# A change to a kernel

A Trainium2 kernel in raw Bass. Each change is traced through the code before it is run; then its result is given, and at the end why.

## The inputs

From the reference program:

~~~python
kernel_name = 'mk_adj_resnorm_d4_adj_256_89f9fb'
~~~

The reference program's inputs, by name, type and shape:

~~~text
x: float32 [16, 1024, 256]
adj: float32 [16, 1024, 1024]
L0_gnn_W_q: float32 [256, 256]
L0_gnn_W_k: float32 [256, 256]
L0_gnn_W_v: float32 [256, 256]
L0_gnn_W_e: float32 [8, 1]
L0_gnn_W_o: float32 [256, 256]
L1_gnn_gamma: float32 [256]
L1_gnn_beta: float32 [256]
L1_gnn_W_self: float32 [256, 256]
L1_gnn_W_neigh: float32 [256, 256]
L2_gnn_W_rel: float32 [256, 256]
L2_gnn_b_rel: float32 [256]
L2_gnn_W_root: float32 [256, 256]
L2_gnn_ln_gamma: float32 [256]
L2_gnn_ln_beta: float32 [256]
L3_gnn_eps: float32 [1]
L3_gnn_W1: float32 [256, 512]
L3_gnn_b1: float32 [512]
L3_gnn_W2: float32 [512, 256]
L3_gnn_b2: float32 [256]
~~~

## The kernel

This version passes the check below. Parts that the changes do not touch are left out, as marked.

~~~python
from contextlib import ExitStack
import concourse.bass as bass
from concourse import mybir
F32 = mybir.dt.float32
F32R = mybir.dt.float32r
BF16 = mybir.dt.bfloat16
I32 = mybir.dt.int32
ALU = mybir.AluOpType
ACT = mybir.ActivationFunctionType
AX = mybir.AxisListType
P = 128
LN_EPS = 1e-5
MASKED = -1e30
WE_FLOOR = 1e-12
KB = 1024
class Tally:
    def __init__(self, sem, per_batch, base=0):
        self.sem, self.per_batch, self.base = sem, per_batch, base
    def at(self, b, count):
        return b * self.per_batch + (self.base + count)
def gnn_stack_kernel(nc: bass.Bass, x, adj, W_qT, W_kT, W_vT, W_e, W_oT, L1_gamma, L1_beta, L1_W_self, L1_W_neigh,
                     L2_W_rel, L2_b_rel, L2_W_root, L2_gamma, L2_beta, L3_eps, L3_W1, L3_b1, L3_W2, L3_b2, out):
    B, N, D = x.shape
    H = W_e.shape[0]
    HD = D // H
    HID = L3_W1.shape[1]
    NT = N // P
    CT = D // P
    KT = HID // P
    HALF = 512
    NH = N // HALF
    TPH = HALF // P
    NP = NT // 2
    G = P // HD
    HG = H // G
    UNITS = NT * H
    GROUPS = UNITS // G
    ROW_SLOTS = 7
    DMA_HEADS = (2, 6)
    POOL_HEADS = H - len(DMA_HEADS)
    PT_SLOTS = 6
    AV_STEPS = ((0, 4), (4, 8))
    EARLY_ADJ = 3
    LAG = 2
    AV_LAG = LAG + G + 1
    OUT_LAG = AV_LAG + len(AV_STEPS)
    TURNS = UNITS + LAG + EARLY_ADJ
    SCALE = float(HD) ** -0.5
    TERMS = 3
    STACK = TERMS * G * 16
# ... lines 51 to 55 left out
    with ctx:
        place = [(nc.sbuf_base + 63) // 64 * 64]
        def at(name, offset, shape, dt):
            return nc.alloc_sbuf_tensor_at(name, shape, dt, offset=offset).ap()
        def sb(name, shape, dt=F32):
            size = 2 if dt == BF16 else 4
            for n in shape[1:]:
                size *= n
            offset = place[0]
            place[0] += (size + 63) // 64 * 64
            return at(name, offset, shape, dt)
        wq = sb("wq", [P, CT, D])
        wk = sb("wk", [P, CT, D])
        wv = sb("wv", [P, CT, D])
        wo = sb("wo", [P, CT, D])
        w_ns = sb("w_ns", [P, CT, 2, D])
        w_rel = sb("w_rel", [P, CT, D])
        w_root = sb("w_root", [P, CT, D])
        w1_hi = sb("w1_hi", [P, CT, HID], F32R)
        w1_lo = sb("w1_lo", [P, CT, HID], F32R)
        w2 = sb("w2", [P, KT, D])
        brel_bc = sb("brel_bc", [P, D])
        b2_bc = sb("b2_bc", [P, D])
        we_bc = sb("we_bc", [P, H])
        we_neg = sb("we_neg", [P, H])
        q_scale = sb("q_scale", [P, CT])
        side = sb("side", [P, H], I32)
        one_eps = sb("one_eps", [P, 1])
        gam = [sb(f"gam{i}", [P, CT]) for i in range(2)]
        bet = [sb(f"bet{i}", [P, CT]) for i in range(2)]
        b1 = sb("b1", [P, KT])
# ... lines 87 to 131 left out
        oT = at("oT", m + 60 * KB, [P, CT, N], F32)
        res = at("res", m, [P, NT, D], F32)
        cur = at("cur", m + 8 * KB, [P, NT, D], F32)
        xn = at("xn", m + 16 * KB, [P, NT, D], F32)
        xT = at("xT", m + 16 * KB, [P, CT, N], F32)
        nT = at("nT", m + 24 * KB, [P, CT, N], F32)
        hT_hi = at("hT_hi", m + 24 * KB, [P, CT, N], F32R)
        hT_lo = at("hT_lo", m, [P, CT, N], F32R)
        w1_raw = at("w1_raw", m, [P, CT, HID], F32)
        we_ge, we_sign, we_abs, we_floor, we_safe, we_inv, we_below = [at(f"we_step{i}", m + 8 * KB + 64 * i, [P, H], F32)
                                                                       for i in range(7)]
        eps_bc = at("eps_bc", m + 9 * KB, [P, 1], F32)
        y_out = [at("y_out0", m + 64 * KB, [P, TPH, D], F32), at("y_out1", m + 60 * KB, [P, TPH, D], F32)]
        z_hi = at("z_hi", m + 32 * KB, [P, NT, D], F32R)
        z_lo = at("z_lo", m + 40 * KB, [P, NT, D], F32R)
        pre = at("pre", m + 48 * KB, [P, NT, D], F32)
        soft = at("soft", m + 56 * KB, [P, NT, D], F32)
        x2d = at("x2d", m + 56 * KB, [P, NT, D], F32)
        uT = at("uT", m + 48 * KB, [P, KT, N], F32)
        def late_bank(k):
            return bank[(6, 4, 5, 7)[k % 4]]
        psum = ctx.enter_context(nc.psum_tensor("psum", [P, 8, HALF], F32))
        bank = [psum[:, i, :] for i in range(8)]
        def score_bank(n, half):
            return bank[2 * (n % 2) + half]
        def pT_bank(k):
            return bank[4 + k % 3]
        out_ps = bank[7][:, 0:P]
        rinv_ps = bank[7][:, P:2 * P]
        def score_pair(n):
            return psum[:, 2 * (n % 2):2 * (n % 2) + 2, :].rearrange("p a j -> p (a j)")
        def sem(name):
            return ctx.enter_context(nc.semaphore(name))
        def tally(name, per_batch, base=0):
            return Tally(sem(name), per_batch, base)
        MOVERS = "ADADADAD"
        def pool_rows(n):
            return n // H * POOL_HEADS + sum(h not in DMA_HEADS for h in range(n % H))
        def moves(who, k):
            return k // len(MOVERS) * MOVERS.count(who) + MOVERS[:k % len(MOVERS)].count(who)
        def moved_by(who, k):
            return MOVERS[k % len(MOVERS)] == who
        WEIGHT_DMAS = 15
        CONSTS = 4
        we_in = sem("we_in")
        we_steps = sem("we_steps")
        q_scaled = sem("q_scaled")
        projections_in = sem("projections_in")
        weights_in = sem("weights_in")
        consts = sem("consts")
        pool_passed = sem("pool_passed")
        dve_passed = sem("dve_passed")
        sp_passed = sem("sp_passed")
        w1_hi_done = sem("w1_hi_done")
        w1_lo_done = sem("w1_lo_done")
        ident_zero = sem("ident_zero")
        ident_done = sem("ident_done")
        x_in = tally("x_in", 32)
        adj_in = [tally(f"adj_in{i}", 16) for i in range(NP)]
        q_stacked = [tally(f"q_stacked{i}", 2 * STACK) for i in range(2)]
        k_stacked = tally("k_stacked", NH * STACK)
        out_stored = tally("out_stored", 32, base=32)
        xT_ps = tally("xT_ps", 4)
        xT_act = tally("xT_act", 2)
# ... lines 196 to 245 left out
        conv_b = tally("conv_b", NP)
        x2d_done = tally("x2d_done", NT)
        shift_steps = [tally(f"shift_steps{i}", 2 * NH) for i in range(2)]
        doubled = tally("doubled", 2 * NH)
        b2_added = tally("b2_added", NT)
        h_ps = tally("h_ps", 4)
        h_hi = tally("h_hi", 4)
        h_lo = tally("h_lo", 4)
        u_ps = tally("u_ps", KT * NH)
        u_act = tally("u_act", KT * NH // 2)
        u_dve = tally("u_dve", KT * NH // 2)
        y3_ps = tally("y3_ps", NP)
        y_done = tally("y_done", NT)
        def rows(t, pair):
            return t[:, 2 * pair:2 * pair + 2, :]
        def half_rows(t, half):
            return t[:, half * TPH:(half + 1) * TPH, :]
        def bank_pair(i):
            return bank[i][:, :].rearrange("p (t d) -> p t d", t=2)
        def over_pair(v):
            return v[:, :].unsqueeze(1).to_broadcast([P, 2, D])
        block = ctx.enter_context(nc.Block())
        @block.sync
        def _(sp):
            def load_projections():
                for dst, src in ((wq, W_qT), (wk, W_kT), (wv, W_vT)):
                    sp.dma_start(dst, src.rearrange("(t p) n -> p t n", p=P)).then_inc(projections_in, 16)
            def load_weights():
                n = 0
                for dst, src in ((wo, W_oT), (w_rel, L2_W_rel), (w_root, L2_W_root), (w1_raw, L3_W1), (w2, L3_W2)):
                    sp.dma_start(dst, src.rearrange("(t p) n -> p t n", p=P)).then_inc(weights_in, 16)
                    n += 1
                for i, src in enumerate((L1_W_neigh, L1_W_self)):
                    sp.dma_start(w_ns[:, :, i, :], src.rearrange("(t p) n -> p t n", p=P)).then_inc(weights_in, 16)
                    n += 1
                for dst, src in ((brel_bc, L2_b_rel), (b2_bc, L3_b2)):
                    sp.dma_start(dst, src.partition_broadcast(P)).then_inc(weights_in, 16)
                    n += 1
                sp.dma_start(eps_bc, L3_eps.partition_broadcast(P)).then_inc(weights_in, 16)
                n += 1
                with nc.allow_non_contiguous_dma("per-partition vectors of a few hundred values"):
                    for dst, src in ((gam[0], L1_gamma), (bet[0], L1_beta), (gam[1], L2_gamma), (bet[1], L2_beta),
                                     (b1, L3_b1)):
                        sp.dma_start(dst, src.rearrange("(t p) -> p t", p=P)).then_inc(weights_in, 16)
                        n += 1
                assert n == WEIGHT_DMAS
            def load_x(b):
                sp.dma_start(x0, x_t[b]).then_inc(x_in.sem, 16)
            def load_adj(b, v, i):
                sp.dma_start(rows(adj_n[v], i), adj_t[b][:, 2 * i:2 * i + 2, :]).then_inc(adj_in[i].sem, 16)
            def stack_k(b, v, half):
                for r in range(G):
                    for part, src in enumerate((k_hi[v], k_lo[v], k_hi[v])):
                        sp.dma_start(ks[HD * part:HD * (part + 1), half, r::G, :].bitcast(F32),
                                     src[HD * r:HD * (r + 1), :, half * HALF:(half + 1) * HALF].bitcast(F32))\
                            .then_inc(k_stacked.sem, 16)
            def stack_q(b, v, pair, quarters=range(G)):
                cols = slice(2 * P * pair, 2 * P * (pair + 1))
                for r in quarters:
                    for part, src in enumerate((q_hi[v], q_hi[v], q_lo[v])):
                        sp.dma_start(qs[v][HD * part:HD * (part + 1), pair % 2, r::G, :].bitcast(F32),
                                     src[HD * r:HD * (r + 1), :, cols].bitcast(F32))\
                            .then_inc(q_stacked[pair % 2].sem, 16)
            def store(b, half):
                sp.wait_ge(y_done.sem, y_done.at(b, TPH * (half + 1)))
                sp.dma_start(out_t[b][:, half * TPH:(half + 1) * TPH, :], y_out[half]).then_inc(out_stored.sem, 16)
            def batch(b, v, has_next):
                for t in range(NT):
                    sp.wait_ge(sided.sem, sided.at(b, 3 * t + 3))
                    sp.sem_inc(sp_passed)
                    for i, h in enumerate(DMA_HEADS):
                        n = H * t + h
                        if n >= ROW_SLOTS:
                            sp.wait_ge(pT_ps.sem, pT_ps.at(b, 2 * (n - ROW_SLOTS) + 2))
                        sp.sem_inc(sp_passed)
                        sp.dma_start(row[:, n % ROW_SLOTS, :], adj_sided[t % 2][:, bass.ds(shift[i], N)])\
                            .then_inc(row_in[i].sem, 16)
                        if t in (2, 4):
                            pair = t // 2 + 1
                            sp.wait_ge(scores.sem, scores.at(b, 2 * H * (pair - 1)))
                            stack_q(b, v, pair, (2 * i, 2 * i + 1))
                sp.wait_ge(bias_done.sem, bias_done.at(b, POOL_HEADS * (NT - 1)))
                sp.sem_inc(sp_passed)
                sp.wait_ge(row_in[1].sem, row_in[1].at(b, 16 * (NT - 1)))
                sp.sem_inc(sp_passed)
                load_x(b)
                if has_next:
                    sp.wait_ge(summed[0].sem, summed[0].at(b, NP))
                    load_x(b + 1)
                    sp.wait_ge(h_ps.sem, h_ps.at(b, CT))
                    sp.wait_ge(qk_hi.sem, qk_hi.at(b + 1, 8))
                    sp.wait_ge(qk_lo.sem, qk_lo.at(b + 1, 8))
                    stack_k(b + 1, 1 - v, 0)
                    for i in range(NP // 2):
                        load_adj(b + 1, 1 - v, i)
                    sp.wait_ge(h_ps.sem, h_ps.at(b, CT * NH))
                    stack_k(b + 1, 1 - v, 1)
                    sp.wait_ge(k_stacked.sem, k_stacked.at(b + 1, NH * STACK))
                    stack_q(b + 1, 1 - v, 0)
                    for i in range(NP // 2, NP):
                        load_adj(b + 1, 1 - v, i)
                    stack_q(b + 1, 1 - v, 1)
                for half in range(NH):
                    store(b, half)
# ... lines 350 to 397 left out
            def norm_shift(b, l, half):
                ts = slice(half * TPH, (half + 1) * TPH)
                pool.wait_ge(rstd_done[l].sem, rstd_done[l].at(b, half + 1))
                nc.gpsimd.tensor_tensor(mean_root[:, :, ts], mv[:, ts, 0:1].rearrange("p t o -> p o t")
                                        .to_broadcast([P, 2, TPH]), rstd[:, :, ts], ALU.mult)\
                    .then_inc(shift_steps[l].sem, 1)
                pool.wait_ge(shift_steps[l].sem, shift_steps[l].at(b, 2 * half + 1))
                pool.sem_inc(pool_passed)
                nc.gpsimd.tensor_scalar(neg_mean[:, :, ts], mean_root[:, :, ts], -1.0, 0.0, ALU.mult, ALU.add)\
                    .then_inc(shift_steps[l].sem, 1)
# ... lines 408 to 410 left out
            def no_edge(b, v, t):
                if t % 2 == 0:
                    pool.wait_ge(adj_in[t // 2].sem, adj_in[t // 2].at(b, 16))
                if t == 0:
                    pool.wait_ge(xT_ps.sem, xT_ps.at(b, 4))
                elif t >= 2:
                    pool.wait_ge(bias_done.sem, bias_done.at(b, POOL_HEADS * (t - 1)))
                    pool.wait_ge(row_in[1].sem, row_in[1].at(b, 16 * (t - 1)))
                pool.sem_inc(pool_passed)
                nc.gpsimd.tensor_scalar(adj_sided[t % 2][:, N:2 * N], adj_n[v][:, t, :], 0.0, -MASKED, ALU.is_equal,
                                        ALU.mult).then_inc(sided.sem, 1)
            def below(b, v, t):
                pool.wait_ge(sided.sem, sided.at(b, 3 * t + 1))
                nc.gpsimd.tensor_tensor(adj_sided[t % 2][:, 0:N], adj_n[v][:, t, :], adj_sided[t % 2][:, N:2 * N],
                                        ALU.subtract).then_inc(sided.sem, 1)
            def above(b, v, t):
                pool.wait_ge(sided.sem, sided.at(b, 3 * t + 2))
                nc.gpsimd.tensor_tensor(adj_sided[t % 2][:, N:2 * N], adj_n[v][:, t, :], adj_sided[t % 2][:, N:2 * N],
                                        ALU.add).then_inc(sided.sem, 1)
            def batch(b, v, has_next):
                for n in range(UNITS):
                    t, h = n // H, n % H
                    if h == 0:
                        pool.wait_ge(sided.sem, sided.at(b, 3 * t + 3))
                    if h not in DMA_HEADS:
                        if n >= ROW_SLOTS:
                            pool.wait_ge(pT_ps.sem, pT_ps.at(b, 2 * (n - ROW_SLOTS) + 2))
                        pool.sem_inc(pool_passed)
                        nc.gpsimd.tensor_copy(row[:, n % ROW_SLOTS, :], adj_sided[t % 2][:, bass.ds(shift[h], N)])\
                            .then_inc(bias_done.sem, 1)
                    if h % 2 == 1 and h < H - 1 and t + 1 < NT:
                        (no_edge, below, above)[h // 2](b, v, t + 1)
                for half in range(NH):
                    norm_root(b, 0, half)
                    norm_shift(b, 0, half)
                pool.wait_ge(shift_steps[0].sem, shift_steps[0].at(b, 2 * NH))
                pool.sem_inc(pool_passed)
                for t in range(NT):
                    nc.gpsimd.tensor_scalar(cur[:, t, :], res[:, t, :], rstd[:, 0, t:t + 1], neg_mean[:, 0, t:t + 1],
                                            ALU.mult, ALU.add).then_inc(x1_done.sem, 1)
                pool.wait_ge(dout_done.sem, dout_done.at(b, 1))
                pool.sem_inc(pool_passed)
                nc.gpsimd.tensor_scalar(deg0, deg, 0.0, 1.0, ALU.is_equal, ALU.mult).then_inc(deg_steps.sem, 1)
                pool.wait_ge(deg_steps.sem, deg_steps.at(b, 1))
                nc.gpsimd.tensor_tensor(deg1, deg, deg0, ALU.add).then_inc(deg_steps.sem, 1)
                pool.wait_ge(deg_steps.sem, deg_steps.at(b, 2))
                nc.gpsimd.tensor_tensor(degp, deg1, nhalf, ALU.pow).then_inc(deg_steps.sem, 1)
                pool.wait_ge(deg_steps.sem, deg_steps.at(b, 3))
                nc.gpsimd.tensor_tensor(s_deg, degp, deg0, ALU.subtract).then_inc(deg_steps.sem, 1)
                pool.wait_ge(deg_steps.sem, deg_steps.at(b, 4))
                pool.sem_inc(pool_passed)
                nc.gpsimd.tensor_scalar(ns_out, s_deg[:, 1, :], -1.0, 0.0, ALU.mult, ALU.add).then_inc(deg_steps.sem, 1)
                for half in range(NH):
                    norm_root(b, 1, half)
                for half in range(NH):
                    norm_shift(b, 1, half)
                    ts = slice(half * TPH, (half + 1) * TPH)
                    pool.wait_ge(shift_steps[1].sem, shift_steps[1].at(b, 2 * (half + 1)))
                    pool.sem_inc(pool_passed)
                    nc.gpsimd.tensor_scalar(root2[:, ts], rstd[:, 0, ts], 2.0, 0.0, ALU.mult, ALU.add)\
                        .then_inc(doubled.sem, 1)
                    nc.gpsimd.tensor_scalar(neg_mean2[:, ts], neg_mean[:, 0, ts], 2.0, 0.0, ALU.mult, ALU.add)\
                        .then_inc(doubled.sem, 1)
                    pool.wait_ge(doubled.sem, doubled.at(b, 2 * (half + 1)))
                    pool.sem_inc(pool_passed)
                    for t in range(half * TPH, (half + 1) * TPH):
                        nc.gpsimd.tensor_scalar(x2d[:, t, :], res[:, t, :], root2[:, t:t + 1], neg_mean2[:, t:t + 1],
                                                ALU.mult, ALU.add).then_inc(x2d_done.sem, 1)
                for half in range(NH):
                    norm_root(b, 2, half)
                pool.wait_ge(h_ps.sem, h_ps.at(b, 4))
                for t in range(NT):
                    nc.gpsimd.tensor_tensor(cur[:, t, :], cur[:, t, :], b2_bc, ALU.add).then_inc(b2_added.sem, 1)
                if has_next:
                    for step in (no_edge, below, above):
                        step(b + 1, 1 - v, 0)
                for half in range(NH):
                    norm_root(b, 3, half)
# ... lines 489 to 496 left out
        def _(act):
            nc.scalar.preload_act_table_set("natural_log_exp_and_others")
            act.wait_ge(q_scaled, G)
            def transpose_x(b):
                for k in (0, 2):
                    act.wait_ge(xT_ps.sem, xT_ps.at(b, k + 1))
                    nc.scalar.activation(xT[:, k % CT, (k // CT) * HALF:(k // CT + 1) * HALF], bank[k], ACT.Copy)\
                        .then_inc(xT_act.sem, 1)
            def project(b, first, hi):
                for k in range(4):
                    act.wait_ge(qk_ps.sem, qk_ps.at(b, first + k + 1))
                    scaled = q_scale[:, k // 2:k // 2 + 1] if first == 0 else 1.0
                    nc.scalar.activation(hi[:, k // 2, (k % 2) * HALF:(k % 2 + 1) * HALF], bank[first + k], ACT.Copy,
                                         scale=scaled).then_inc(qk_hi.sem, 1)
            def project_v(b):
                for k in (0, 2):
                    act.wait_ge(v_ps.sem, v_ps.at(b, k + 1))
                    nc.scalar.activation(rows(v_sb, k), bank_pair(4 + k), ACT.Copy).then_inc(v_act.sem, 1)
            def batch(b, v, has_next):
                def adjT_high(k):
                    act.wait_ge(adjT_ps.sem, adjT_ps.at(b, k + 1))
                    half, j = k // NT, k % NT
                    nc.scalar.activation(adjT_hi[v][:, half, j, :], late_bank(k),
                                         ACT.Identity, accum_out=d_part[:, 1, j, half:half + 1])\
                        .then_inc(adjT_hi_done.sem, 1)
# ... lines 522 to 553 left out
                def normalise(half):
                    act.wait_ge(shift_steps[0].sem, shift_steps[0].at(b, 2 * (half + 1)))
                    for t in range(half * TPH, (half + 1) * TPH):
                        nc.scalar.activation(xn[:, t, :], res[:, t, :], ACT.Identity, scale=rstd[:, 1, t:t + 1],
                                             bias=neg_mean[:, 1, t:t + 1]).then_inc(xn_done[0].sem, 1)
                for k in range(EARLY_ADJ, NT * NH):
                    adjT_high(k)
# ... lines 561 to 563 left out
                def norm_transposed(l, half, first):
                    k = CT * half
                    act.wait_ge(nT_ps[l].sem, nT_ps[l].at(b, k + 1))
                    nc.scalar.activation(nT[:, 0, half * HALF:(half + 1) * HALF], bank[first + k], ACT.Identity,
                                         scale=gam[l][:, 0:1], bias=bet[l][:, 0:1]).then_inc(nT_act[l].sem, 1)
                for half in range(NH):
                    norm_transposed(0, half, 0)
                for t in range(NT):
                    act.wait_ge(zs_ps.sem, zs_ps.at(b, t + 1))
                    nc.scalar.activation(pre[:, t, :], late_bank(t)[:, D:2 * D], ACT.Copy).then_inc(self_sb.sem, 1)
                    if t == 0:
                        act.wait_ge(deg_steps.sem, deg_steps.at(b, 4))
                    nc.scalar.activation(z_hi[:, t, :], late_bank(t)[:, 0:D], ACT.Copy, scale=s_deg[:, 0, t:t + 1])\
                        .then_inc(z_hi_done[0].sem, 1)
                for t in range(NT):
# ... lines 579 to 582 left out
                    act.wait_ge(exp_done.sem, exp_done.at(b, t + 1))
                    nc.scalar.activation(soft[:, t, :], soft[:, t, :], ACT.Ln, bias=1.0).then_inc(ln_done.sem, 1)
                    if t == NT - 2:
                        norm_transposed(1, 0, 4)
                for half in range(NH):
                    if half == 1:
                        norm_transposed(1, 1, 4)
                    for i in range(half * NP // NH, (half + 1) * NP // NH):
                        act.wait_ge(z2_ps.sem, z2_ps.at(b, i + 1))
                        nc.scalar.activation(rows(z_hi, i), bank_pair(i), ACT.Copy).then_inc(z_hi_done[1].sem, 1)
                if has_next:
                    transpose_x(b + 1)
                    project(b + 1, 0, q_hi[1 - v])
                act.wait_ge(conv_ps.sem, conv_ps.at(b, NP))
                for i in range(NP):
                    act.wait_ge(x3_done.sem, x3_done.at(b, 2 * i + 2))
                    nc.scalar.activation(rows(z_hi, i), rows(cur, i), ACT.Copy).then_inc(z_hi_done[2].sem, 1)
                if has_next:
                    project(b + 1, 4, k_hi[1 - v])
                for k in range(CT * NH):
                    act.wait_ge(h_ps.sem, h_ps.at(b, k + 1))
                    nc.scalar.activation(hT_hi[:, k % 2, (k // 2) * HALF:(k // 2 + 1) * HALF], bank[k], ACT.Copy)\
                        .then_inc(h_hi.sem, 1)
                for k in range(0, KT * NH, 2):
                    act.wait_ge(u_ps.sem, u_ps.at(b, k + 1))
                    nc.scalar.activation(uT[:, k % KT, (k // KT) * HALF:(k // KT + 1) * HALF], bank[4 + k % 4][:, :],
                                         ACT.Relu, bias=b1[:, k % KT:k % KT + 1]).then_inc(u_act.sem, 1)
                if has_next:
                    project_v(b + 1)
            transpose_x(0)
            project(0, 0, q_hi[0])
            project(0, 4, k_hi[0])
            project_v(0)
            act.wait_ge(weights_in, 16 * WEIGHT_DMAS)
            nc.scalar.activation(w1_hi, w1_raw, ACT.Copy).then_inc(w1_hi_done, 1)
            with act.Fori(0, B - 2, 2) as b:
                batch(b, 0, True)
                batch(b + 1, 1, True)
            batch(B - 2, 0, True)
            batch(B - 1, 1, False)
        @block.vector
        def _(dve):
            nc.vector.memset(row_sum, 0.0).then_inc(summed[3].sem, NP)
            nc.vector.memset(row_inv, 0.0).then_inc(out_stored.sem, 32)
            dve.wait_ge(we_in, 16)
            nc.vector.tensor_scalar(we_ge, we_bc, 0.0, 2.0, ALU.is_ge, ALU.mult).then_inc(we_steps, 1)
            dve.wait_ge(we_steps, 1)
            nc.vector.tensor_scalar(we_sign, we_ge, -1.0, 0.0, ALU.add, ALU.add).then_inc(we_steps, 1)
            nc.vector.tensor_scalar(we_below, we_ge, -0.5 * N, float(N), ALU.mult, ALU.add).then_inc(we_steps, 1)
            dve.wait_ge(we_steps, 3)
            nc.vector.tensor_copy(side, we_below).then_inc(we_steps, 1)
            nc.vector.tensor_tensor(we_abs, we_bc, we_sign, ALU.mult).then_inc(we_steps, 1)
            dve.wait_ge(we_steps, 5)
            nc.vector.tensor_scalar(we_floor, we_abs, WE_FLOOR, 0.0, ALU.max, ALU.add).then_inc(we_steps, 1)
            dve.wait_ge(we_steps, 6)
            nc.vector.tensor_tensor(we_safe, we_floor, we_sign, ALU.mult).then_inc(we_steps, 1)
            dve.wait_ge(we_steps, 7)
            nc.vector.tensor_scalar(we_neg, we_safe, -1.0, 0.0, ALU.mult, ALU.add).then_inc(we_steps, 1)
            nc.vector.reciprocal(we_inv, we_safe).then_inc(we_steps, 1)
            dve.wait_ge(we_steps, 9)
            for r in range(G):
                nc.vector.tensor_scalar(q_scale[HD * r:HD * (r + 1), :], we_inv[HD * r:HD * (r + 1), r::G], SCALE, 0.0,
                                        ALU.mult, ALU.add).then_inc(q_scaled, 1)
            dve.wait_ge(q_scaled, G)
            def transpose_x(b):
                for k in (1, 3):
                    dve.wait_ge(xT_ps.sem, xT_ps.at(b, k + 1))
                    nc.vector.tensor_copy(xT[:, k % CT, (k // CT) * HALF:(k // CT + 1) * HALF], bank[k])\
                        .then_inc(xT_dve.sem, 1)
            def project(b, first, hi, lo):
                for k in range(4):
                    dve.wait_ge(qk_hi.sem, qk_hi.at(b, first + k + 1))
                    cols = slice((k % 2) * HALF, (k % 2 + 1) * HALF)
                    scaled = q_scale[:, k // 2:k // 2 + 1] if first == 0 else 1.0
                    nc.vector.scalar_tensor_tensor(lo[:, k // 2, cols], bank[first + k], scaled,
                                                   hi[:, k // 2, cols].bitcast(F32), ALU.mult, ALU.subtract)\
                        .then_inc(qk_lo.sem, 1)
            def project_v(b):
                for k in (1, 3):
                    dve.wait_ge(v_ps.sem, v_ps.at(b, k + 1))
                    nc.vector.tensor_copy(rows(v_sb, k), bank_pair(4 + k)).then_inc(v_dve.sem, 1)
            def batch(b, v, has_next):
                def adjT_low(k):
                    dve.wait_ge(adjT_hi_done.sem, adjT_hi_done.at(b, k + 1))
                    half, j = k // NT, k % NT
                    nc.vector.tensor_tensor(adjT_lo[:, half, j, :], late_bank(k),
                                            adjT_hi[v][:, half, j, :].bitcast(F32), ALU.subtract)\
                        .then_inc(adjT_lo_done.sem, 1)
# ... lines 671 to 707 left out
                def row_stats(l, i, ts=None):
                    dve.wait_ge(summed[l].sem, summed[l].at(b, i + 1))
                    for t in ts or (2 * i, 2 * i + 1):
                        nc.vector.bn_stats(bn6[:, t, :], res[:, t, :]).then_inc(bn_done[l].sem, 1)
                def row_moments(l, half):
                    dve.wait_ge(bn_done[l].sem, bn_done[l].at(b, TPH * (half + 1)))
                    dve.sem_inc(dve_passed)
                    for t in range(half * TPH, (half + 1) * TPH):
                        nc.vector.bn_aggr(mv[:, t, :], bn6[:, t, :]).then_inc(mv_done[l].sem, 1)
                def normalise(l, half, kind, dst, done):
                    dve.wait_ge(rstd_done[l].sem, rstd_done[l].at(b, half + 1))
                    for i in range(TPH):
                        t = half * TPH + i
                        nc.vector.tensor_scalar(dst[:, i, :], res[:, t, :], mv[:, t, 0:1], rstd[:, kind, t:t + 1],
                                                ALU.subtract, ALU.mult).then_inc(done.sem, 1)
                def norm_transposed(l, half, first):
                    k = CT * half + 1
                    dve.wait_ge(nT_ps[l].sem, nT_ps[l].at(b, k + 1))
                    nc.vector.tensor_scalar(nT[:, 1, half * HALF:(half + 1) * HALF], bank[first + k],
                                            gam[l][:, 1:2], bet[l][:, 1:2], ALU.mult, ALU.add)\
                        .then_inc(nT_dve[l].sem, 1)
                dve.wait_ge(x_in.sem, x_in.at(b, 32))
                for i in range(NP):
                    dve.wait_ge(y0_ps.sem, y0_ps.at(b, i + 1))
                    nc.vector.tensor_tensor(rows(res, i), bank_pair(i), rows(x0, i), ALU.add).then_inc(summed[0].sem, 1)
                    row_stats(0, i)
                    if i % 2:
# ... lines 735 to 753 left out
                def add_softplus(t):
                    dve.wait_ge(relu_done.sem, relu_done.at(b, t + 1))
                    dve.wait_ge(ln_done.sem, ln_done.at(b, t + 1))
                    nc.vector.tensor_tensor(res[:, t, :], pre[:, t, :], soft[:, t, :], ALU.add).then_inc(summed[1].sem, 1)
                    row_stats(1, t, (t,))
                for t in range(NT):
                    dve.wait_ge(agg_ps.sem, agg_ps.at(b, t + 1))
                    nc.vector.scalar_tensor_tensor(pre[:, t, :], bank[t % 4][:, 0:D], ns_out[:, t:t + 1], pre[:, t, :],
                                                   ALU.mult, ALU.add).then_inc(pre_done.sem, 1)
                    if t >= 1:
                        add_softplus(t - 1)
# ... lines 765 to 776 left out
                def z2_low(i):
                    dve.wait_ge(z_hi_done[1].sem, z_hi_done[1].at(b, i + 1))
                    nc.vector.tensor_tensor(rows(z_lo, i), bank_pair(i), rows(z_hi, i).bitcast(F32), ALU.subtract)\
                        .then_inc(z_lo_done[1].sem, 1)
# ... lines 781 to 804 left out
                    nc.vector.tensor_tensor(rows(z_lo, i), rows(cur, i), rows(z_hi, i).bitcast(F32), ALU.subtract)\
                        .then_inc(z_lo_done[2].sem, 1)
                if has_next:
                    project(b + 1, 4, k_hi[1 - v], k_lo[1 - v])
                for k in range(CT * NH):
                    dve.wait_ge(h_hi.sem, h_hi.at(b, k + 1))
                    cols = slice((k // 2) * HALF, (k // 2 + 1) * HALF)
                    nc.vector.tensor_tensor(hT_lo[:, k % 2, cols], bank[k], hT_hi[:, k % 2, cols].bitcast(F32),
                                            ALU.subtract).then_inc(h_lo.sem, 1)
                for k in range(1, KT * NH, 2):
                    dve.wait_ge(u_ps.sem, u_ps.at(b, k + 1))
                    nc.vector.tensor_scalar(uT[:, k % KT, (k // KT) * HALF:(k // KT + 1) * HALF], bank[4 + k % 4],
                                            b1[:, k % KT:k % KT + 1], 0.0, ALU.add, ALU.max).then_inc(u_dve.sem, 1)
                for i in range(NP):
                    dve.wait_ge(b2_added.sem, b2_added.at(b, 2 * i + 2))
                    dve.wait_ge(y3_ps.sem, y3_ps.at(b, i + 1))
                    nc.vector.tensor_tensor(rows(res, i), bank_pair(i), rows(cur, i), ALU.add)\
                        .then_inc(summed[3].sem, 1)
                    row_stats(3, i)
                    if i % 2:
                        row_moments(3, i // 2)
                        normalise(3, i // 2, 0, y_out[i // 2], y_done)
                if has_next:
                    project_v(b + 1)
            transpose_x(0)
            project(0, 0, q_hi[0], q_lo[0])
            project(0, 4, k_hi[0], k_lo[0])
            project_v(0)
            dve.wait_ge(weights_in, 16 * WEIGHT_DMAS)
            dve.wait_ge(w1_hi_done, 1)
            nc.vector.tensor_tensor(w1_lo, w1_raw, w1_hi.bitcast(F32), ALU.subtract).then_inc(w1_lo_done, 1)
            with dve.Fori(0, B - 2, 2) as b:
                batch(b, 0, True)
                batch(b + 1, 1, True)
            batch(B - 2, 0, True)
            batch(B - 1, 1, False)
        @block.tensor
        def _(pe):
            def split_product(dst, lhs_hi, lhs_lo, rhs_hi, rhs_lo, start, stop):
                nc.tensor.matmul(dst, lhs_hi, rhs_lo, start=start, stop=False)
                nc.tensor.matmul(dst, lhs_hi, rhs_hi, start=False, stop=False)
                return nc.tensor.matmul(dst, lhs_lo, rhs_hi, start=False, stop=stop)
            def rows_transposed(src, half, first, done):
                for c in range(CT):
                    for j in range(TPH):
                        last = nc.tensor.transpose(bank[first + half * CT + c][:, j * P:(j + 1) * P],
                                                   src[:, half * TPH + j, c * P:(c + 1) * P], ident)
                    last.then_inc(done.sem, 1)
            def transpose_x(b):
                pe.wait_ge(x_in.sem, x_in.at(b, 16))
                for half in range(NH):
                    rows_transposed(x0, half, 0, xT_ps)
            def project(b, k, w):
                for c in range(CT):
                    last = nc.tensor.matmul(bank[k], w[:, c, k % 4 // 2 * P:(k % 4 // 2 + 1) * P],
                                            xT[:, c, k % 2 * HALF:(k % 2 + 1) * HALF], start=c == 0, stop=c == CT - 1)
                last.then_inc(qk_ps.sem, 1)
            def project_v(b):
                for i in range(NP):
                    for t in (2 * i, 2 * i + 1):
                        for c in range(CT):
                            last = nc.tensor.matmul(bank[4 + i][:, (t % 2) * D:(t % 2 + 1) * D],
                                                    xT[:, c, t * P:(t + 1) * P], wv[:, c, :],
                                                    start=c == 0, stop=c == CT - 1)
                    last.then_inc(v_ps.sem, 1)
            def batch(b, v, has_next):
                pe.wait_ge(k_stacked.sem, k_stacked.at(b, NH * STACK))
                pe.wait_ge(summed[3].sem, summed[3].at(b, 0))
                def transpose_adj(k):
# ... lines 874 to 878 left out
                        pe.wait_ge(pT_dve.sem, pT_dve.at(b, moves("D", 2 * UNITS - 2 + k)))
                    if k >= 4:
                        pe.wait_ge(adjT_lo_done.sem, adjT_lo_done.at(b, k - 3))
                    for i in range(TPH):
                        last = nc.tensor.transpose(late_bank(k)[:, i * P:(i + 1) * P],
                                                   adj_n[v][:, half * TPH + i, j * P:(j + 1) * P], ident)
                    last.then_inc(adjT_ps.sem, 1)
                for n in range(TURNS):
                    if n < UNITS:
# ... lines 888 to 893 left out
                        for half in range(NH):
                            last = nc.tensor.matmul(score_bank(n, half),
                                                    qs[v][0:TERMS * HD, pair % 2, h, t % 2 * P:(t % 2 + 1) * P],
                                                    ks[0:TERMS * HD, half, h, :], start=True, stop=True)
                        last.then_inc(scores.sem, 1)
                    if n == LAG:
                        pe.wait_ge(v_act.sem, v_act.at(b, 2))
# ... lines 901 to 905 left out
                            pe.wait_ge(pT_dve.sem, pT_dve.at(b, moves("D", 2 * G * (g + 1))))
# ... lines 907 to 915 left out
                    if 0 <= g < GROUPS and step == len(AV_STEPS) - 1:
                        pe.wait_ge(rinv_done.sem, rinv_done.at(b, g + 1))
                        for r in range(G):
                            u = G * g + r
                            last = nc.tensor.matmul(rinv_ps[HD * r:HD * (r + 1), :],
                                                    row_inv[:, u:u + 1].to_broadcast([P, HD]), ident,
                                                    start=True, stop=True)
                        last.then_inc(av.sem, 1)
                    if LAG <= n < UNITS + LAG:
                        u = n - LAG
# ... lines 926 to 930 left out
                                pe.wait_ge(pT_dve.sem, pT_dve.at(b, moves("D", k - 2)))
# ... lines 932 to 939 left out
                for i in range(NP):
# ... lines 941 to 947 left out
                    for k in range(3 + 2 * i, 5 + 2 * i if i < NP - 1 else NT * NH):
                        transpose_adj(k)
                def aggregate(dst, t, start, z_ready=None):
                    for j in range(NT):
                        if z_ready is not None:
                            pe.wait_ge(z_ready.sem, z_ready.at(b, j + 1))
                        half, rws = t // TPH, slice(t % TPH * P, (t % TPH + 1) * P)
                        last = split_product(dst, adjT_hi[v][:, half, j, rws], adjT_lo[:, half, j, rws], z_hi[:, j, :],
                                             z_lo[:, j, :], start and j == 0, j == NT - 1)
                    return last
# ... lines 958 to 960 left out
                for t in range(NT):
# ... lines 962 to 968 left out
                    for c in range(CT):
                        last = nc.tensor.matmul(late_bank(t), nT[:, c, t * P:(t + 1) * P],
                                                w_ns[:, c, :, :].rearrange("p a d -> p (a d)"),
                                                start=c == 0, stop=c == CT - 1)
                    last.then_inc(zs_ps.sem, 1)
                for t in range(NT):
                    if t >= 4:
                        pe.wait_ge(pre_done.sem, pre_done.at(b, t - 3))
                    if t == NT - 1:
                        pe.wait_ge(xn_done[1].sem, xn_done[1].at(b, TPH))
                        rows_transposed(xn, 0, 4, nT_ps[1])
                    aggregate(bank[t % 4][:, 0:D], t, True, z_lo_done[0] if t == 0 else None).then_inc(agg_ps.sem, 1)
                def root(i, t):
                    for c in range(CT):
                        nc.tensor.matmul(bank[4 + i][:, (t % 2) * D:(t % 2 + 1) * D], nT[:, c, t * P:(t + 1) * P],
                                         w_root[:, c, :], start=c == 0, stop=False)
                for half in range(NH):
# ... lines 986 to 992 left out
                    for i in range(half * NP // NH, (half + 1) * NP // NH):
                        for t in (2 * i, 2 * i + 1):
                            for c in range(CT):
                                last = nc.tensor.matmul(bank[i][:, (t % 2) * D:(t % 2 + 1) * D],
                                                        nT[:, c, t * P:(t + 1) * P], w_rel[:, c, :],
                                                        start=c == 0, stop=c == CT - 1)
                        last.then_inc(z2_ps.sem, 1)
                    for i in range(half * NP // NH, (half + 1) * NP // NH):
                        root(i, 2 * i)
# ... lines 1002 to 1004 left out
                for i in range(NP):
                    for t in (2 * i, 2 * i + 1):
# ... lines 1007 to 1009 left out
                        last = aggregate(dst, t, False)
                    last.then_inc(conv_ps.sem, 1)
                if has_next:
                    pe.wait_ge(xT_act.sem, xT_act.at(b + 1, 2))
# ... lines 1014 to 1022 left out
                for k in range(CT * NH):
# ... lines 1024 to 1028 left out
                    for i in range(TPH):
                        last = nc.tensor.matmul(bank[k][:, i * P:(i + 1) * P], cur[:, half * TPH + i, feats], diag_eps,
                                                start=False, stop=i == TPH - 1)
                    last.then_inc(h_ps.sem, 1)
                if has_next:
                    pe.wait_ge(qk_lo.sem, qk_lo.at(b + 1, 8))
                for k in range(KT * NH):
                    half, o = k // KT, k % KT
                    if o == 0:
                        pe.wait_ge(h_lo.sem, h_lo.at(b, CT * (half + 1)))
                    if k >= 4:
                        pe.wait_ge((u_act, u_dve)[k % 2].sem, (u_act, u_dve)[k % 2].at(b, (k - 4) // 2 + 1))
                    for c in range(CT):
                        outs, cols = slice(o * P, (o + 1) * P), slice(half * HALF, (half + 1) * HALF)
                        last = split_product(bank[4 + k % 4], w1_hi[:, c, outs], w1_lo[:, c, outs], hT_hi[:, c, cols],
                                             hT_lo[:, c, cols], c == 0, c == CT - 1)
                    last.then_inc(u_ps.sem, 1)
                for i in range(NP):
                    if i % (NP // NH) == 0:
                        half = i // (NP // NH)
                        pe.wait_ge(u_act.sem, u_act.at(b, (half + 1) * KT // 2))
                        pe.wait_ge(u_dve.sem, u_dve.at(b, (half + 1) * KT // 2))
                    for t in (2 * i, 2 * i + 1):
                        for c in range(KT):
                            last = nc.tensor.matmul(bank[i][:, (t % 2) * D:(t % 2 + 1) * D],
                                                    uT[:, c, t * P:(t + 1) * P], w2[:, c, :],
                                                    start=c == 0, stop=c == KT - 1)
                    last.then_inc(y3_ps.sem, 1)
                if has_next:
                    project_v(b + 1)
            pe.wait_ge(ident_done, 1)
            transpose_x(0)
            pe.wait_ge(projections_in, 3 * 16)
            pe.wait_ge(xT_act.sem, xT_act.at(0, 2))
            pe.wait_ge(xT_dve.sem, xT_dve.at(0, 2))
            for k in range(8):
                project(0, k, (wq, wk)[k // 4])
            pe.wait_ge(qk_lo.sem, qk_lo.at(0, 8))
            project_v(0)
            pe.wait_ge(consts, CONSTS)
            pe.wait_ge(weights_in, 16 * WEIGHT_DMAS)
            pe.wait_ge(w1_lo_done, 1)
            with pe.Fori(0, B - 2, 2) as b:
                batch(b, 0, True)
                batch(b + 1, 1, True)
            batch(B - 2, 0, True)
            batch(B - 1, 1, False)
_INS = ["x", "adj", "L0_gnn_W_q", "L0_gnn_W_k", "L0_gnn_W_v", "L0_gnn_W_e", "L0_gnn_W_o", "L1_gnn_gamma",
        "L1_gnn_beta", "L1_gnn_W_self", "L1_gnn_W_neigh", "L2_gnn_W_rel", "L2_gnn_b_rel", "L2_gnn_W_root",
        "L2_gnn_ln_gamma", "L2_gnn_ln_beta", "L3_gnn_eps", "L3_gnn_W1", "L3_gnn_b1", "L3_gnn_W2", "L3_gnn_b2"]
_TRANSPOSED = ("L0_gnn_W_q", "L0_gnn_W_k", "L0_gnn_W_v", "L0_gnn_W_o")
def kernel(**inputs):
# ... lines 1081 to 1086 left out
    for name in _INS:
# ... lines 1088 to 1090 left out
        args.append(nc.dram_tensor(f"in_{name}_dram", a.shape, _mybir.dt.from_np(a.dtype), kind="ExternalInput").ap())
    shape = tuple(inputs["x"].shape)
    args.append(nc.dram_tensor("out_0_dram", shape, _mybir.dt.from_np(_np.dtype("float32")), kind="ExternalOutput").ap())
# ... lines 1094 to 1097 left out
~~~

## The check

Each version is built for the chip and then run in the instruction-level simulator with its race detector on. The run must end, and the outputs must be finite and agree with the reference within bounds. A version can fail by a data race, a semaphore race, a deadlock, NaN or inf, wrong values, a read of memory that it has not written, or a refusal by the build. The simulator fills memory that was never written with NaN and refuses most reads of bytes that still belong to an earlier tile.

## Change 1, to the kernel above

~~~diff
--- before.py
+++ after.py
@@ -73,7 +73,8 @@
         w_root = sb("w_root", [P, CT, D])
         w1_hi = sb("w1_hi", [P, CT, HID], F32R)
         w1_lo = sb("w1_lo", [P, CT, HID], F32R)
-        w2 = sb("w2", [P, KT, D])
+        w2_hi = sb("w2_hi", [P, KT, D], F32R)
+        w2_lo = sb("w2_lo", [P, KT, D], F32R)
         brel_bc = sb("brel_bc", [P, D])
         b2_bc = sb("b2_bc", [P, D])
         we_bc = sb("we_bc", [P, H])
@@ -138,6 +139,7 @@
         hT_hi = at("hT_hi", m + 24 * KB, [P, CT, N], F32R)
         hT_lo = at("hT_lo", m, [P, CT, N], F32R)
         w1_raw = at("w1_raw", m, [P, CT, HID], F32)
+        w2_raw = at("w2_raw", m + 4 * KB, [P, KT, D], F32)
         we_ge, we_sign, we_abs, we_floor, we_safe, we_inv, we_below = [at(f"we_step{i}", m + 8 * KB + 64 * i, [P, H], F32)
                                                                        for i in range(7)]
         eps_bc = at("eps_bc", m + 9 * KB, [P, 1], F32)
@@ -147,7 +149,9 @@
         pre = at("pre", m + 48 * KB, [P, NT, D], F32)
         soft = at("soft", m + 56 * KB, [P, NT, D], F32)
         x2d = at("x2d", m + 56 * KB, [P, NT, D], F32)
-        uT = at("uT", m + 48 * KB, [P, KT, N], F32)
+        uT_hi = at("uT_hi", m + 48 * KB, [P, KT, N], F32R)
+        u_raw = at("u_raw", m + 32 * KB, [P, KT, N], F32)
+        uT_lo = at("uT_lo", m + 32 * KB, [P, KT, N], F32R)
         def late_bank(k):
             return bank[(6, 4, 5, 7)[k % 4]]
         psum = ctx.enter_context(nc.psum_tensor("psum", [P, 8, HALF], F32))
@@ -182,8 +186,8 @@
         pool_passed = sem("pool_passed")
         dve_passed = sem("dve_passed")
         sp_passed = sem("sp_passed")
-        w1_hi_done = sem("w1_hi_done")
-        w1_lo_done = sem("w1_lo_done")
+        w12_hi_done = sem("w12_hi_done")
+        w12_lo_done = sem("w12_lo_done")
         ident_zero = sem("ident_zero")
         ident_done = sem("ident_done")
         x_in = tally("x_in", 32)
@@ -252,8 +256,10 @@
         h_hi = tally("h_hi", 4)
         h_lo = tally("h_lo", 4)
         u_ps = tally("u_ps", KT * NH)
+        u_hi = tally("u_hi", KT * NH)
         u_act = tally("u_act", KT * NH // 2)
         u_dve = tally("u_dve", KT * NH // 2)
+        u_lo = tally("u_lo", KT * NH)
         y3_ps = tally("y3_ps", NP)
         y_done = tally("y_done", NT)
         def rows(t, pair):
@@ -272,7 +278,7 @@
                     sp.dma_start(dst, src.rearrange("(t p) n -> p t n", p=P)).then_inc(projections_in, 16)
             def load_weights():
                 n = 0
-                for dst, src in ((wo, W_oT), (w_rel, L2_W_rel), (w_root, L2_W_root), (w1_raw, L3_W1), (w2, L3_W2)):
+                for dst, src in ((wo, W_oT), (w_rel, L2_W_rel), (w_root, L2_W_root), (w1_raw, L3_W1), (w2_raw, L3_W2)):
                     sp.dma_start(dst, src.rearrange("(t p) n -> p t n", p=P)).then_inc(weights_in, 16)
                     n += 1
                 for i, src in enumerate((L1_W_neigh, L1_W_self)):
@@ -603,10 +609,14 @@
                     act.wait_ge(h_ps.sem, h_ps.at(b, k + 1))
                     nc.scalar.activation(hT_hi[:, k % 2, (k // 2) * HALF:(k // 2 + 1) * HALF], bank[k], ACT.Copy)\
                         .then_inc(h_hi.sem, 1)
-                for k in range(0, KT * NH, 2):
+                for k in range(KT * NH):
                     act.wait_ge(u_ps.sem, u_ps.at(b, k + 1))
-                    nc.scalar.activation(uT[:, k % KT, (k // KT) * HALF:(k // KT + 1) * HALF], bank[4 + k % 4][:, :],
-                                         ACT.Relu, bias=b1[:, k % KT:k % KT + 1]).then_inc(u_act.sem, 1)
+                    cols = slice((k // KT) * HALF, (k // KT + 1) * HALF)
+                    nc.scalar.activation(uT_hi[:, k % KT, cols], bank[4 + k % 4][:, :], ACT.Relu,
+                                         bias=b1[:, k % KT:k % KT + 1]).then_inc(u_hi.sem, 1)
+                    if k % 2 == 0:
+                        nc.scalar.activation(u_raw[:, k % KT, cols], bank[4 + k % 4][:, :], ACT.Relu,
+                                             bias=b1[:, k % KT:k % KT + 1]).then_inc(u_act.sem, 1)
                 if has_next:
                     project_v(b + 1)
             transpose_x(0)
@@ -614,7 +624,8 @@
             project(0, 4, k_hi[0])
             project_v(0)
             act.wait_ge(weights_in, 16 * WEIGHT_DMAS)
-            nc.scalar.activation(w1_hi, w1_raw, ACT.Copy).then_inc(w1_hi_done, 1)
+            nc.scalar.activation(w1_hi, w1_raw, ACT.Copy).then_inc(w12_hi_done, 1)
+            nc.scalar.activation(w2_hi, w2_raw, ACT.Copy).then_inc(w12_hi_done, 1)
             with act.Fori(0, B - 2, 2) as b:
                 batch(b, 0, True)
                 batch(b + 1, 1, True)
@@ -811,10 +822,19 @@
                     cols = slice((k // 2) * HALF, (k // 2 + 1) * HALF)
                     nc.vector.tensor_tensor(hT_lo[:, k % 2, cols], bank[k], hT_hi[:, k % 2, cols].bitcast(F32),
                                             ALU.subtract).then_inc(h_lo.sem, 1)
-                for k in range(1, KT * NH, 2):
-                    dve.wait_ge(u_ps.sem, u_ps.at(b, k + 1))
-                    nc.vector.tensor_scalar(uT[:, k % KT, (k // KT) * HALF:(k // KT + 1) * HALF], bank[4 + k % 4],
-                                            b1[:, k % KT:k % KT + 1], 0.0, ALU.add, ALU.max).then_inc(u_dve.sem, 1)
+                def u_low(k):
+                    dve.wait_ge((u_act, u_dve)[k % 2].sem, (u_act, u_dve)[k % 2].at(b, k // 2 + 1))
+                    dve.wait_ge(u_hi.sem, u_hi.at(b, k + 1))
+                    cols = slice((k // KT) * HALF, (k // KT + 1) * HALF)
+                    nc.vector.tensor_tensor(uT_lo[:, k % KT, cols], u_raw[:, k % KT, cols],
+                                            uT_hi[:, k % KT, cols].bitcast(F32), ALU.subtract).then_inc(u_lo.sem, 1)
+                for k in range(0, KT * NH, 2):
+                    u_low(k)
+                    dve.wait_ge(u_ps.sem, u_ps.at(b, k + 2))
+                    nc.vector.tensor_scalar(u_raw[:, (k + 1) % KT, (k // KT) * HALF:(k // KT + 1) * HALF],
+                                            bank[4 + (k + 1) % 4], b1[:, (k + 1) % KT:(k + 1) % KT + 1], 0.0, ALU.add,
+                                            ALU.max).then_inc(u_dve.sem, 1)
+                    u_low(k + 1)
                 for i in range(NP):
                     dve.wait_ge(b2_added.sem, b2_added.at(b, 2 * i + 2))
                     dve.wait_ge(y3_ps.sem, y3_ps.at(b, i + 1))
@@ -831,8 +851,9 @@
             project(0, 4, k_hi[0], k_lo[0])
             project_v(0)
             dve.wait_ge(weights_in, 16 * WEIGHT_DMAS)
-            dve.wait_ge(w1_hi_done, 1)
-            nc.vector.tensor_tensor(w1_lo, w1_raw, w1_hi.bitcast(F32), ALU.subtract).then_inc(w1_lo_done, 1)
+            dve.wait_ge(w12_hi_done, 2)
+            nc.vector.tensor_tensor(w1_lo, w1_raw, w1_hi.bitcast(F32), ALU.subtract).then_inc(w12_lo_done, 1)
+            nc.vector.tensor_tensor(w2_lo, w2_raw, w2_hi.bitcast(F32), ALU.subtract).then_inc(w12_lo_done, 1)
             with dve.Fori(0, B - 2, 2) as b:
                 batch(b, 0, True)
                 batch(b + 1, 1, True)
@@ -1037,6 +1058,7 @@
                     if o == 0:
                         pe.wait_ge(h_lo.sem, h_lo.at(b, CT * (half + 1)))
                     if k >= 4:
+                        pe.wait_ge(u_hi.sem, u_hi.at(b, k - 3))
                         pe.wait_ge((u_act, u_dve)[k % 2].sem, (u_act, u_dve)[k % 2].at(b, (k - 4) // 2 + 1))
                     for c in range(CT):
                         outs, cols = slice(o * P, (o + 1) * P), slice(half * HALF, (half + 1) * HALF)
@@ -1046,13 +1068,12 @@
                 for i in range(NP):
                     if i % (NP // NH) == 0:
                         half = i // (NP // NH)
-                        pe.wait_ge(u_act.sem, u_act.at(b, (half + 1) * KT // 2))
-                        pe.wait_ge(u_dve.sem, u_dve.at(b, (half + 1) * KT // 2))
+                        pe.wait_ge(u_lo.sem, u_lo.at(b, (half + 1) * KT))
                     for t in (2 * i, 2 * i + 1):
                         for c in range(KT):
-                            last = nc.tensor.matmul(bank[i][:, (t % 2) * D:(t % 2 + 1) * D],
-                                                    uT[:, c, t * P:(t + 1) * P], w2[:, c, :],
-                                                    start=c == 0, stop=c == KT - 1)
+                            last = split_product(bank[i][:, (t % 2) * D:(t % 2 + 1) * D],
+                                                 uT_hi[:, c, t * P:(t + 1) * P], uT_lo[:, c, t * P:(t + 1) * P],
+                                                 w2_hi[:, c, :], w2_lo[:, c, :], c == 0, c == KT - 1)
                     last.then_inc(y3_ps.sem, 1)
                 if has_next:
                     project_v(b + 1)
@@ -1067,7 +1088,7 @@
             project_v(0)
             pe.wait_ge(consts, CONSTS)
             pe.wait_ge(weights_in, 16 * WEIGHT_DMAS)
-            pe.wait_ge(w1_lo_done, 1)
+            pe.wait_ge(w12_lo_done, 2)
             with pe.Fori(0, B - 2, 2) as b:
                 batch(b, 0, True)
                 batch(b + 1, 1, True)
~~~

### Trace

1. Hunks in order.
 - `w2` becomes resident `w2_hi`, `w2_lo` (F32R).
 - `w2_raw` is placed at m+4 KB.
 - `uT` becomes `uT_hi` at m+48 KB, with `u_raw` and `uT_lo` both at m+32 KB.
 - `w1_hi_done`/`w1_lo_done` become `w12_*`. Tallies `u_hi` (8 per batch) and `u_lo` (8) are added.
 - SP loads `w2_raw` instead of `w2`.
 - ACT writes `uT_hi` for every k, and `u_raw` for even k. It also makes `w2_hi`.
 - DVE gains `u_low` and writes `u_raw` for odd k. It also makes `w2_lo`.
 - PE waits on `u_hi` before reusing a bank and on `u_lo` before y3. It uses `split_product` for y3 and waits `w12_lo_done` 2.

2. Sizes. `summed` banks and `bank_pair` view 512 columns as 2 by D, so D=256 and CT=2. `MOVERS`, `half*NP//NH` and `we_inv[...]` with `HD=32` are consistent with N=1024, NT=8. `uT` at m+48 KB ending where `y_out0` begins (m+64 KB) gives KT=4, HID=512. Then `w1_raw` is 2·512·4 = 4 KB (m to m+4), and `w2_raw` is 4·256·4 = 4 KB (m+4 to m+8), stopping exactly below `we_step0` at m+8 KB. `uT_hi` is 16 KB (48 to 64) and `u_raw` 16 KB (32 to 48). They do not meet each other, nor `hT_hi` (24 to 32) or `hT_lo` (0 to 8).

3. Space. Resident growth is 4 KB per partition. The total depends on lines 87 to 131, which are left out, so it cannot be formed.

4. Is `w2_raw` complete and still intact when read? ACT waits `weights_in` at 16·15; the count of DMAs is unchanged. ACT increments `w12_hi_done` twice, and DVE waits for 2 before both subtractions. `res` overwrites m..m+8 KB only later on DVE, after `y0_ps`, and PE enters its batches only after `w12_lo_done` reaches 2. The printed writers are therefore ordered; placements among the omitted lines are not shown.

5. Does `u_raw` overwrite live `z_hi`/`z_lo`? For k=0 ACT waits `u_ps.at(b, 1)`. That increment is on a PE matmul issued after all matmuls that read z for h, and the Trainium skill's TensorE page states matmuls start and complete in program order. DVE's reads of `z_hi` for `z_lo` precede PE's use of `z_lo`. For k=2 ACT writes m+40 KB, over `z_lo`, under the same protection. DVE's k=1 waits `u_ps` 2. That suspicion closes.

6. Does `uT_hi` hit `x2d` (m+56 to 64) or `y_out1` (m+60 to 64)? `x3_done` is waited on by ACT before the layer-3 `z_hi` casts, so its inputs are finished. `y_out[1]` is written after `y3_ps` reaches 4, when PE has read every `uT_hi` slice.

7. The in-place subtraction. `u_low(0)` waits `u_act` 1 and `u_hi` 1, then reads `u_raw[:,0,0:512]` and writes the same addresses as `uT_lo`. Input and output coincide element for element, both 4 bytes wide. `u_low(1)` waits `u_dve` 1, which covers DVE's own preceding write, and `u_hi` 2. At k=6, `u_act` 4 and `u_hi` 7; at k=7, `u_dve` 4 and `u_hi` 8. Counts reach 8, 4, 4, 8 per batch, matching the tallies.

8. PE progress. k=4 waits `u_hi` 1 and `u_act` 1; k=5 waits `u_hi` 2 and `u_dve` 1; k=7 waits `u_hi` 4 and `u_dve` 2. All come from `u_ps` up to 4, which PE has already issued. ACT needs no DVE result in this loop. No cycle appears. Half 0 of y3 waits `u_lo` 4 and half 1 waits 8, and each implies the matching `u_hi`, so both operands are written.

9. Could y3 or `project_v(b + 1)` write a bank still being read? y3 writes banks 0 to 3, whose readers ended at `h_lo`. Banks 4 to 7 are taken after `u_lo` 8, which implies all `u_hi`, `u_act` and `u_dve` events.

10. Who reads the u banks together? Before the change, ACT took k=0,2,... and DVE took k=1,3,...: disjoint banks. Now ACT runs `nc.scalar.activation(uT_hi[:, k % KT, cols], bank[4 + k % 4][:, :]` for odd k too. DVE reads `bank[4 + (k + 1) % 4]` for that same odd index.

11. First trip, index 1, bank 5. ACT's read waits only on `u_ps` 2, and DVE's read waits on `u_ps` 2 as well. Before it DVE has run `u_low(0)`, which needs `u_act` 1 and `u_hi` 1. Both are increments from ACT's k=0 work; neither covers ACT's k=1 read. DVE's wait on `u_hi` 2 sits in `u_low(1)`, after its bank read. ACT never waits for `u_dve`. So no edge runs in either direction between the two accesses of bank 5, all 128 partitions.

12. A middle and the last trip. Index 3 uses bank 7: ACT waits `u_ps` 4, DVE waits `u_ps` 4 after `u_low(2)`. Index 7 uses bank 7 again with `u_ps` 8 for both. The earlier DVE wait, `u_hi` 7, stops one short of the ACT read that increments `u_hi` to 8. Same gap each time.

13. Can they overlap in time? After k=0's `u_raw` activation, ACT goes directly to bank 5, while DVE does a 512-column subtraction and then reads bank 5. If PE's index 1 product arrives late, both are released by the same increment. For index 1 an early product may separate them by duration only, which is not an ordering.

14. Is read against read a fault? The values would agree in a plain memory. The Trainium skill's PSUM page, however, includes ScalarE-read with VectorE-read on one bank and quadrant among the pairs that raise `PSUM_COLLISION`, with wrong data returned. The neighbouring code orders such pairs: `project` waits `qk_hi`, the h split waits `h_hi`, `adjT_low` waits `adjT_hi_done`. The new odd-index pair lacks that edge. Even indexes are clean: both reads are on ACT, and DVE uses SBUF `u_raw`.

15. Other operands. `w2_hi`/`w2_lo` and `uT_hi`/`uT_lo` are all F32R for `split_product`, whose order `lhs_hi, lhs_lo, rhs_hi, rhs_lo` matches the call. Start is on the first product of c=0 and stop on the last of c=3. The dropped lo·lo term is tiny. Values should agree with the reference if the reads are clean.

16. Weighing. Semaphore counts, aliasing in printed buffers, and arithmetic hold. The one fault found is the unordered ACT and DVE access to PSUM banks 5 and 7 for odd indexes, present in every batch. The forecast is a PSUM bank conflict reported as a race; the residual doubt is whether the detector counts two reads, and the unseen SBUF layout.

Verdict before the run: it fails with a data race (chance of passing: 30 in 100).

### Result

The version failed with a data race.

~~~text
PsumBankConflict: PSUM bank conflict (core 0): DVE READ(psum) and the earlier Activation READ(psum) both use PSUM bank 5, partitions 0-31, and nothing orders them: the earlier instruction is Activation instruction #267 and engine DVE is only synchronized with Activation instructions through #266.
Prior Instruction I-3866 : ACT Activation wait:S[u_ps]>=R[Activation_tmp_3704] out=[dt.float32r@uT_hi_142_set+1024:[[4096, 128], [1, 512]]] in=[dt.float32@psum_set+2560:[[4096, 128], [1, 512]], dt.float32@b1_71_set+1:[[4, 128], [1, 1]], 1, 0] func=ActivationFunctionType.Relu  update:S[u_hi]++1
Current Instruction I-7233 : DVE TensorScalarPtr wait:S[u_ps]>=R[DVE_tmp_6963] out=[dt.float32@u_raw_143_set+1024:[[4096, 128], [1, 512]]] in=[dt.float32@psum_set+2560:[[4096, 128], [1, 512]], dt.float32@b1_71_set+1:[[4, 128], [1, 1]], 0] op0=AluOpType.add reverse0=False op1=AluOpType.max reverse1=False apply_transpose=False is_tensor_scalar_addr=False is_scalar_tensor_tensor=False is_tensor_tensor_scan=False negate_second_output=False  update:S[u_dve]++1
~~~

## Trying a fix

Step 11 found this fault: DVE's `tensor_scalar` read of PSUM bank 5 meets ACT's `uT_hi` read, Activation instruction #267. DVE is synchronized only through #266, the even-index `u_raw` activation. Waiting on `u_hi` instead of `u_ps` supplies the edge at every odd index.

~~~diff
--- before.py
+++ after.py
@@ -831,5 +831,5 @@
                 for k in range(0, KT * NH, 2):
                     u_low(k)
-                    dve.wait_ge(u_ps.sem, u_ps.at(b, k + 2))
+                    dve.wait_ge(u_hi.sem, u_hi.at(b, k + 2))
                     nc.vector.tensor_scalar(u_raw[:, (k + 1) % KT, (k // KT) * HALF:(k // KT + 1) * HALF],
                                             bank[4 + (k + 1) % 4], b1[:, (k + 1) % KT:(k + 1) % KT + 1], 0.0, ALU.add,
~~~

Count `k + 2` of `u_hi` is ACT's read of the same bank, and ACT has waited for `u_ps` there, so the product remains covered. ACT waits for no DVE result in this loop, so no cycle arises, and no count changes. PE still waits for both readers before reusing a bank. The remaining doubt is a second fault in the widened use of m+32 KB to m+48 KB, or the space total, since some placements are left out. Chance of passing: 84 in 100.

The patched version passed the check.

The run confirms that the wait on `u_hi` closes the race, and that no second fault stops this version in the simulator; it was not run on a chip. The patch cures the fault and gives up only the overlap of the two odd-index reads. The forecast's "ACT waits for no DVE result in this loop" holds for direct waits alone: ACT's k=5 needs `u_ps` 6, which PE issues after `u_dve` 1.

## Why change 1 failed

The rule is in the Trainium skill's PSUM page: ScalarE and VectorE accesses to one bank and quadrant must be ordered, two reads included. By that page, overlapping reads on a chip raise `PSUM_COLLISION` and mostly return wrong data, so the failing version could give wrong results on a chip. Before the change ACT read only even products, in banks 4 and 6, and DVE only odd ones, in banks 5 and 7, so in this loop the two engines never read the same bank.

The trace in hindsight. Steps 10 to 12 decided it, with step 14 supplying the read-against-read rule.

Step 8 is false in "ACT needs no DVE result in this loop". ACT's k=5 waits for `u_ps` 6, and PE issues that product only after `u_dve` 1. No cycle follows, in the failing version or in the patched version. There `u_dve` 1 needs `u_hi` 2, and so only `u_ps` 2, besides ACT's index 0 work through `u_low(0)`.

Steps 5 and 6 lean on left-out lines for the earlier users of `z_lo` and `x2d`.

The failing run settles step 16's doubt over whether two reads count. The patched version shows that the layout of step 3 fits.

To carry over. When a second engine is made to access a PSUM bank and quadrant that another engine also accesses, check that waits, directly or through other engines, order one access after the other's completion, even when both are reads; a shared wait on the matmul's semaphore does not order two reads that follow it.
